# A change to a kernel

A Trainium2 kernel in raw Bass. Each change is traced through the code before it is run; then its result is given, and at the end why.

## The inputs

The reference program's inputs, by name, type and shape:

~~~text
x: float32 [16, 256, 256]
ctx_768: float32 [16, 77, 192]
mask_BxS2_bk0: bool [16, 77]
mask_BxS_bf1: bool [16, 256]
mask_BxS2_bf1: bool [16, 77]
L0_attn_W: float32 [256, 256]
L0_xattn_W_q: float32 [256, 512]
L0_xattn_W_k: float32 [192, 512]
L0_xattn_W_v: float32 [192, 512]
L0_xattn_W_o: float32 [512, 256]
L0_xattn_b_o: float32 [256]
L0_ffn_router_w: float32 [256, 8]
L0_ffn_router_b: float32 [8]
L0_ffn_W1: float32 [8, 256, 1024]
L0_ffn_b1: float32 [8, 1024]
L0_ffn_W2: float32 [8, 1024, 256]
L0_ffn_b2: float32 [8, 256]
L1_attn_ln1_g: float32 [256]
L1_attn_ln1_b: float32 [256]
L1_attn_ln2_g: float32 [256]
L1_attn_ln2_b: float32 [256]
L1_attn_time_mix_k: float32 [256]
L1_attn_time_mix_v: float32 [256]
L1_attn_time_mix_r: float32 [256]
L1_attn_time_decay: float32 [256]
L1_attn_time_first: float32 [256]
L1_attn_Wk: float32 [256, 256]
L1_attn_Wv: float32 [256, 256]
L1_attn_Wr: float32 [256, 256]
L1_attn_Wo: float32 [256, 256]
L1_attn_cmix_k: float32 [256]
L1_attn_cmix_r: float32 [256]
L1_attn_Wck: float32 [1024, 256]
L1_attn_Wcv: float32 [256, 1024]
L1_attn_Wcr: float32 [256, 256]
L1_xattn_Wq: float32 [256, 128]
L1_xattn_Wk: float32 [192, 128]
L1_xattn_Wv: float32 [192, 256]
L1_xattn_W_film_in: float32 [256, 512]
L1_xattn_b_film_in: float32 [512]
L1_xattn_W_film_out: float32 [256, 512]
L1_xattn_b_film_out: float32 [512]
L1_xattn_g_norm_in: float32 [256]
L1_xattn_b_norm_in: float32 [256]
L1_xattn_g_norm_out: float32 [256]
L1_xattn_b_norm_out: float32 [256]
L1_xattn_g_ffn: float32 [256]
L1_xattn_b_ffn: float32 [256]
L1_xattn_W1: float32 [256, 1024]
L1_xattn_b1: float32 [1024]
L1_xattn_W2: float32 [1024, 256]
L1_xattn_b2: float32 [256]
L1_xattn_log_dt: float32 [256]
L1_xattn_A_re: float32 [256, 64]
L1_xattn_A_im: float32 [256, 64]
L1_xattn_C_re: float32 [256, 64]
L1_xattn_C_im: float32 [256, 64]
L1_xattn_D_skip: float32 [256]
L1_xattn_mod_gate: float32 []
L1_ffn_weights: float32 [256, 256]
L1_ffn_scale: float32 [256]
L1_ffn_bias: float32 [256]
~~~

## The kernel

This version passes the check below. Parts that the changes do not touch are left out, as marked.

~~~python
from contextlib import ExitStack
import numpy as np
import concourse.bass as bass
from concourse import mybir
F32 = mybir.dt.float32
I32 = mybir.dt.int32
U32 = mybir.dt.uint32
U8 = mybir.dt.uint8
ALU = mybir.AluOpType
ACT = mybir.ActivationFunctionType
AX = mybir.AxisListType
P = 128
B, S, D = 16, 256, 256
KD = D // P
NT = B * S // P
# ... lines 16 to 22 left out
    engine.sem_inc(s["settled"], 1)
# ... lines 24 to 30 left out
def semaphores(nc, ctx, prefix, names):
    return groups(nc, ctx, (prefix, names))[0]
# ... lines 33 to 51 left out
        last = nc.vector.bn_stats(st[:, t, :], x)
# ... lines 53 to 56 left out
        last = nc.vector.bn_aggr(mv[:, t, :], st[:, t, :])
# ... lines 58 to 66 left out
def past(engine, sem, i):
    if i >= 0:
        engine.wait_ge(sem, i + 1)
def attention_and_router(nc, args, X, k, hot, xs_dram, chunks, cxT, cxU, sent, scattered):
    WINDOW, KEYS = 64, 192
    J, C, H, DH, E = 77, 192, 8, 64, 8
# ... lines 73 to 75 left out
    with ExitStack() as ctx:
        def sb(name, shape, dt=F32):
            return ctx.enter_context(nc.sbuf_tensor("A_" + name, shape, dt))
        def ps(name, shape):
            return ctx.enter_context(nc.psum_tensor("A_" + name, shape, F32))
# ... lines 81 to 84 left out
        rw, rb, number = sb("rw", [P, KD, E]), sb("rb", [P, E]), sb("number", [P, E])
# ... lines 86 to 119 left out
        def x_of(i):
            return X[:, 2 * i:2 * i + 2, :]
# ... lines 122 to 157 left out
        def _(pool):
# ... lines 159 to 173 left out
            def rstd(s, mv, var, out, i):
                pool.wait_ge(s["aggr"], i + 1)
                nc.gpsimd.tensor_scalar(var[:], mv[:, :, 1], EPS, None, ALU.add).then_inc(s["var"], 1)
                pool.wait_ge(s["var"], i + 1)
                nc.gpsimd.tensor_tensor(out[:], var[:], k["minus_half"][:], ALU.pow).then_inc(s["rstd"], 1)
# ... lines 179 to 212 left out
        def _(dve):
            ve = nc.vector
            def stats(s, st, mv, x, i):
                for t in range(2):
                    last = ve.bn_stats(st[:, t, :], x[:, t, :])
                last.then_inc(s["stats"], 1)
                dve.wait_ge(s["stats"], i + 1)
                for t in range(2):
                    last = ve.bn_aggr(mv[:, t, :], st[:, t, :])
                last.then_inc(s["aggr"], 1)
            def apply(s, mv, rs, x, h, i):
                dve.wait_ge(s["rstd"], i + 1)
                for t in range(2):
                    last = ve.tensor_scalar(h[:, t, :], x[:, t, :], mv[:, t, 0:1], rs[:, t:t + 1],
                                            ALU.subtract, ALU.mult)
                last.then_inc(s["h"], 1)
# ... lines 229 to 391 left out
        def _(act):
# ... lines 393 to 416 left out
            def values(i):
                act.wait_ge(b["v"], i // 2 + 1)
                for parity, bank in ((0, p_out[0:J, :]), (1, p_turn[0:J].rearrange("p a b -> p (a b)"))):
                    ac.activation(v[:, parity, :], bank, ACT.Copy).then_inc(b["vcopy"], 1)
            def turned_probs_A(i):
                act.wait_ge(a["prTp"], i + 1)
                ac.activation(prTA[:], p_A[:], ACT.Copy).then_inc(a["prT"], 1)
# ... lines 424 to 441 left out
            def turned_probs_B(i, t):
                act.wait_ge(b[f"T{t}"], i + 1)
                src = p_qa if t == 0 else p_s
                ac.activation(prTB[:, :, t, :], src[0:J].rearrange("j a (c q) -> j (a c) q", q=P),
                              ACT.Copy).then_inc(b[f"prT{t}"], 1)
# ... lines 447 to 456 left out
            ac.activation(cxe[:, :, 1, :], cx[:, :, P:C], ACT.Copy).then_inc(ld["cxe"], 1)
# ... lines 458 to 492 left out
        def _(pe):
            te = nc.tensor
# ... lines 495 to 547 left out
            def scores_A(i):
                pe.wait_ge(a["qT"], i + 1)
# ... lines 550 to 589 left out
            def attend_A(i):
                pe.wait_ge(a["prT"], i + 1)
                pe.wait_ge(a["qT"], i + 1)
# ... lines 593 to 649 left out
            for n in range(B + 4):
# ... lines 651 to 656 left out
                if n == 3:
                    pe.wait_ge(ld["rw"], 32)
# ... lines 659 to 699 left out
def place_rows(nc, args, hot, place, owner, source, W2, loaded, sent, E, BLOCKS):
    with ExitStack() as ctx:
        def sb(name, shape, dt=F32):
            return ctx.enter_context(nc.sbuf_tensor("R_" + name, shape, dt))
        tot, row = sb("tot", [P, E]), sb("row", [P, NT, E])
# ... lines 705 to 709 left out
        c = semaphores(nc, ctx, "Rc", "number counts step place owner")
# ... lines 711 to 755 left out
def expert_blocks(nc, args, k, owner, source, xs_dram, ys_dram, W2, loaded, scattered, E, F, BLOCKS, X, y, ahead, lw, folded_film,
# ... lines 757 to 759 left out
    with ExitStack() as ctx:
        def sb(name, shape, dt=F32):
            return ctx.enter_context(nc.sbuf_tensor("F_" + name, shape, dt))
        def ps(name, shape):
            return ctx.enter_context(nc.psum_tensor("F_" + name, shape, F32))
        xs, b1, b2 = sb("xs", [P, XB, D]), sb("b1", [P, 2, FB]), sb("b2", [P, 2, D])
        st, mv = sb("st", [P, 6]), sb("mv", [P, 2])
        var, rstd = sb("var", [P, 1]), sb("rstd", [P, 1])
# ... lines 768 to 777 left out
        gate = sb("gate", [P, 1])
# ... lines 779 to 790 left out
        row = spare[0:1, 3840:4864]
# ... lines 792 to 810 left out
        def _(sp):
# ... lines 812 to 847 left out
            def store_film():
                sp.wait_ge(c["row"], 1)
                sp.dma_start(folded_row, row).then_inc(c["out"], 16)
                sp.wait_ge(c["fold"], 1)
                sp.dma_start(folded_film, Wvf).then_inc(c["out"], 16)
            def turn_kernel():
# ... lines 854 to 861 left out
                sp.dma_start(KT, kdram.rearrange("(k p) d -> p k d", p=P)).then_inc(c["again"], 16)
# ... lines 863 to 909 left out
        def _(pool):
            for i in range(BLOCKS):
# ... lines 912 to 914 left out
                nc.gpsimd.tensor_tensor(rstd[:], var[:], k["minus_half"][:, 0:1], ALU.pow).then_inc(s["rstd"], 1)
        @block.vector
        def _(dve):
            ve = nc.vector
            def stats(i):
                dve.wait_ge(dma[f"xs{i % XB}"], 16 * (i // XB + 1))
                ve.bn_stats(st[:], xs[:, i % XB, :]).then_inc(s["stats"], 1)
                dve.wait_ge(s["stats"], i + 1)
                ve.bn_aggr(mv[:], st[:]).then_inc(s["aggr"], 1)
            def normalise(i):
                dve.wait_ge(s["rstd"], i + 1)
# ... lines 926 to 950 left out
            def fold_row():
# ... lines 952 to 958 left out
                ve.tensor_tensor(row[:, 0:D], row[:, 0:D], g_in[0:1, :], ALU.mult).then_inc(c["row"], 1)
# ... lines 960 to 1045 left out
            def add_skip():
                dve.wait_ge(c["again"], 16)
# ... lines 1048 to 1106 left out
        def _(act):
# ... lines 1108 to 1127 left out
            def keep_film(kb):
                act.wait_ge(c["vf"], kb + 1)
                nc.scalar.activation(Wvf[:, kb, :].rearrange("p (a f) -> p a f", a=2), p_k2, ACT.Copy,
                                     scale=gate[:, 0:1]).then_inc(c["copied"], 1)
# ... lines 1132 to 1154 left out
                    last = nc.tensor.transpose(p_hT[:, kb * P:(kb + 1) * P], h[:, kb * P:(kb + 1) * P], k["ident"][:])
# ... lines 1156 to 1225 left out
def latest(engine, *users):
    for sem, i in users:
        if 0 <= i < B:
            engine.wait_ge(sem, i + 1)
            return
def mixing_and_state_space(nc, args, k, place, ys_dram, cxT, cxU, out, ahead, lw, folded_film, folded_row, spectrum_in):
    J, C, H, DH, DM = 77, 192, 4, 32, 4 * D
# ... lines 1233 to 1238 stand in the diff
    ROWS = ("L1_xattn_g_norm_out", "L1_xattn_b_norm_out", "L1_xattn_b2", "L1_ffn_bias")
    with ExitStack() as ctx:
        def sb(name, shape, dt=F32):
            return ctx.enter_context(nc.sbuf_tensor("E_" + name, shape, dt))
        def ps(name, shape):
            return ctx.enter_context(nc.psum_tensor("E_" + name, shape, F32))
        w = {"sign": sb("sign", [P, KD, D]), "scale": sb("scale", [P, D]), "Wvf": sb("Wvf", [P, 2, 4 * D]),
             "VW": sb("VW", [J + 1, 4 * D])}
        fourier = {"fwd": sb("fwd", [P, 2 * P]), "spec": sb("spec", [P, 4, D])}
        inv, Wq, Wk = sb("inv", [P, 2, P]), sb("Wq", [P, KD, P]), sb("Wk", [P, 2, P])
# ... lines 1249 to 1254 stand in the diff
        rowb = {n: sb(n, [P, D]) for n in ROWS}
        col = {n: ahead[n] for n in COLUMNS}
# ... lines 1257 to 1259 left out
        X = sb("X", [P, 2 * RING, D])
# ... lines 1261 to 1267 left out
        L1, L2, LE, L3, L4, L6 = (norm(n) for n in ("1", "2", "E", "3", "4", "6"))
        v2D, rsD, v2E, rsE = (sb(n, [P, 2]) for n in ("v2D", "rs2D", "v2E", "rs2E"))
        hD, n1D, x1 = sb("hD", [P, 2, 2, D]), sb("n1D", [P, 2, D]), sb("x1", [P, 2, D])
        mix, mixB = sb("mix", [P, 3, KD, S]), sb("mixB", [P, 2, 3, KD, S])
        cmix, cmixB = sb("cmix", [P, 2, KD, S]), sb("cmixB", [P, 2, 2, KD, S])
        diff, ex4 = sb("diff", [P, KD, S]), sb("ex4", [P, 4, KD, S])
        val, gate = sb("val", [P, KD, S]), sb("gate_", [P, KD, S])
# ... lines 1275 to 1283 left out
        am, amT = sb("am", [P, 2, J]), sb("amT", [J + 1, S])
        fo, tB = sb("fo", [P, 2, D]), sb("tB", [P, 4, D])
        tA, tC, tD = sb("tA", [P, 4, D]), u[:], x1[:]
        n3, xb = sb("n3", [P, 2, D]), sb("xb", [P, 2, D])
        ob = tB[:, 0:2]
        p_T, p_Y = ps("pT", [P, 2, 256]), ps("pY", [P, 2, 256])
        p_K, p_U, p_S = ps("pK", [P, 4, 256]), ps("pU", [P, 4, 256]), ps("pS", [P, 2, 512])
        row = {n: rowb[n][:].unsqueeze(1).to_broadcast([P, 2, D]) for n in ROWS}
        d = semaphores(nc, ctx, "D", "init cols ag1 rs1 rsD h n1 T1 mA mB mix kp vp rp diff val gate r4 r123 ppn ex "
                       "num den inv rw state op x1 ag2 rs2 n2 xx1")
# ... lines 1294 to 1300 stand in the diff
        block = ctx.enter_context(nc.Block())
# ... lines 1302 to 1307 stand in the diff
            return p_U[:].rearrange("p q d -> p (q d)").rearrange("p (a f) -> p a f", a=2) if b % 2 else p_S[:]
        @block.sync
        def _(sp):
# ... lines 1311 to 1334 left out
            def load_context(j):
                if j >= 2:
                    sp.wait_ge(e["fp1"], j - 1)
                sp.dma_start(VW[j % 2][0:J, :], vw_dram[j % 2, J * (j // 2):J * (j // 2) + J]).then_inc(cw[f"vw{j % 2}"], 16)
# ... lines 1339 to 1344 left out
            load_context(0)
            load_context(1)
# ... lines 1347 to 1358 stand in the diff
            steps = 0
            def chained(instruction):
                nonlocal steps
                steps += 1
                instruction.then_inc(step["pool"], 1)
# ... lines 1364 to 1370 stand in the diff
                        out=X[:, n % (2 * RING), :], out_offset=None, in_=ys_dram,
                        in_offset=bass.IndirectOffsetOnAxis(ap=place[:, n:n + 1].bitcast(U32), axis=0)
                    ).then_inc(fet[f"x{t % RING}"], 16)
            def rstd(aggr, L, sem, i, users):
                pool.wait_ge(aggr, i + 1)
                for user in users:
                    past(pool, user, i - 1)
                chained(g.tensor_scalar(L["var"][:], L["mv"][:, :, 1], EPS, None, ALU.add))
                chained(g.tensor_scalar(L["nm"][:], L["mv"][:, :, 0], -1.0, None, ALU.mult))
                settled()
                chained(g.tensor_tensor(L["rs"][:], L["var"][:], k["minus_half"][:], ALU.pow))
                settled()
                g.tensor_tensor(L["nmr"][:], L["nm"][:], L["rs"][:], ALU.mult).then_inc(sem, 1)
# ... lines 1384 to 1400 left out
            def state(t):
# ... lines 1402 to 1411 left out
                g.tensor_tensor(aa[:], aa[:], ex4[:, 3], ALU.add).then_inc(d["state"], 1)
            def add_norm_bias(i):
                pool.wait_ge(e["h"], i + 1)
                pool.wait_ge(e["agE"], i + 1)
                g.tensor_tensor(x_of(i), x_of(i), row["L1_xattn_b_norm_out"], ALU.add).then_inc(f["Xb"], 1)
            def add_b2(i):
                pool.wait_ge(e["xt"], i + 1)
                past(pool, f["x"], i - 1)
                g.tensor_tensor(xb[:], fo[:], row["L1_xattn_b2"], ALU.add).then_inc(e["xb"], 1)
            def add_x1(t):
                pool.wait_ge(d["x1"], t + 1)
                pool.wait_ge(d["h"], t + 1)
                g.tensor_tensor(x_of(t), x_of(t), x1[:], ALU.add).then_inc(d["xx1"], 1)
# ... lines 1425 to 1430 stand in the diff
            g.memset(pp[:], -1e38).then_inc(d["init"], 1)
# ... lines 1432 to 1436 left out
            g.memset(amT[64:J + 1, :], 1.0).then_inc(d["init"], 1)
# ... lines 1438 to 1442 left out
                pool.wait_ge(d["init"], 7 + hd)
# ... lines 1444 to 1470 stand in the diff
        def _(dve):
            v = nc.vector
            steps = 0
            def chained(instruction):
                nonlocal steps
                steps += 1
                instruction.then_inc(step["dve"], 1)
            def settled():
                dve.wait_ge(step["dve"], steps)
            def stats(L, x, sem):
                for a in range(2):
                    last = v.bn_stats(L["st"][:, a, :], x[:, a, :])
                chained(last)
                settled()
                for a in range(2):
                    last = v.bn_aggr(L["mv"][:, a, :], L["st"][:, a, :])
                last.then_inc(sem, 1)
# ... lines 1488 to 1507 left out
            def stats_1(t):
                dve.wait_ge(fet[f"x{t % RING}"], 32 * (t // RING + 1))
                past(dve, d["rsD"], t - 1)
                stats(L1, x_of(t), d["ag1"])
            def add_mix(t):
                dve.wait_ge(d["mA"], t + 1)
                past(dve, d["mB"], t - 1)
                v.tensor_tensor(mix[:], mix[:], mixB[:, (t + 1) % 2], ALU.add).then_inc(d["mix"], 1)
            def difference(t):
# ... lines 1517 to 1519 left out
                v.tensor_tensor(diff[:], pp[:], p_K[:, 0:2], ALU.subtract).then_inc(d["diff"], 1)
            def new_maximum(t):
                dve.wait_ge(d["r4"], t + 1)
                dve.wait_ge(d["diff"], t + 1)
                v.tensor_tensor(pp[:], p_K[:, 0:2], ex4[:, 3], ALU.add).then_inc(d["ppn"], 1)
            def numerator(t):
# ... lines 1526 to 1529 left out
                v.tensor_tensor(num[:], ex4[:, 0], aa[:], ALU.mult).then_inc(d["num"], 1)
# ... lines 1531 to 1534 left out
            def denominator(t):
                settled()
                v.tensor_tensor(ex4[:, 0], ex4[:, 0], ex4[:, 1], ALU.add).then_inc(d["den"], 1)
            def invert(t):
                dve.wait_ge(d["den"], t + 1)
                v.reciprocal(ex4[:, 0], ex4[:, 0]).then_inc(d["inv"], 1)
            def gated(t):
# ... lines 1542 to 1544 left out
                dve.wait_ge(d["gate"], t + 1)
                v.scalar_tensor_tensor(out=num[:], in0=gate[:], scalar=1.0, in1=num[:], op0=ALU.add,
                                       op1=ALU.mult).then_inc(d["rw"], 1)
            def residual(t):
# ... lines 1549 to 1551 left out
                v.scalar_tensor_tensor(out=x1[:], in0=p_Y[:], scalar=0.5, in1=hD[:, t % 2], op0=ALU.mult,
                                       op1=ALU.add).then_inc(d["x1"], 1)
                dve.wait_ge(d["x1"], t + 1)
# ... lines 1555 to 1571 left out
            def keys(j):
                past(dve, e["sc"], j - 1)
                chained(v.tensor_scalar(vbias[:], vmask[:, j, :], 1.0, 1e30, ALU.subtract, ALU.mult))
                dve.wait_ge(e["qT"], j + 1)
# ... lines 1576 to 1616 left out
            def film(j, t):
# ... lines 1618 to 1620 left out
                chained(v.tensor_tensor(u[:, t, :], u[:, t, :], p_S[:, 0, 0:D], ALU.mult))
                settled()
                v.tensor_tensor(u[:, t, :], u[:, t, :], p_S[:, 0, D:2 * D], ALU.add).then_inc(e["u"], 1)
                dve.wait_ge(e[f"fo{t}"], j + 1)
                v.tensor_tensor(hE[:, j % 2, t, :], hE[:, j % 2, t, :], p_S[:, 1, D:2 * D], ALU.add).then_inc(e["hs"], 1)
            def spectrum(i):
# ... lines 1627 to 1633 stand in the diff
                    v.tensor_tensor(dst, p_U[:], fourier["spec"][:, part:part + 1, :].to_broadcast([P, 4, D]), ALU.mult)
                for part, dst in ((2, tC), (3, tD)):
# ... lines 1636 to 1638 left out
                if i >= LAST:
                    dve.wait_ge(e["tAB"], i + 1)
                    chained(v.tensor_tensor(tB[:, 2:4], tB[:, 2:4], tD, ALU.add))
                    chained(v.tensor_tensor(tA[:, 2:4], tA[:, 2:4], tC, ALU.add))
                    settled()
# ... lines 1644 to 1654 left out
            def add_network(p):
                dve.wait_ge(e["ffp"], 2 * p + 2)
                dve.wait_ge(e["xb"], p + 1)
                v.tensor_tensor(xb[:], p_Y[:], xb[:], ALU.add).then_inc(f["xf"], 1)
                dve.wait_ge(f["xf"], p + 1)
                stats(L4, xb, f["ag4"])
            def norm_out(p):
                dve.wait_ge(f["rs4"], p + 1)
                dve.wait_ge(f["Xb"], p + 1)
                gO = rowb["L1_xattn_g_norm_out"]
                for a in range(2):
                    chained(v.scalar_tensor_tensor(out=xb[:, a, :], in0=xb[:, a, :], scalar=L4["mv"][:, a, 0:1], in1=gO[:],
                                                   op0=ALU.subtract, op1=ALU.mult))
                for a in range(2):
                    dve.wait_ge(step["dve"], steps - 1 + a)
# ... lines 1670 to 1677 stand in the diff
                    dve.wait_ge(f["out"], 16 * p)
                v.tensor_tensor(ob, p_U[:, 2:4], row["L1_ffn_bias"], ALU.add).then_inc(f["z"], 1)
            def bounded(p):
                dve.wait_ge(f["z"], p + 1)
                chained(v.tensor_scalar(ob, ob, 100.0, -100.0, ALU.min, ALU.max))
                settled()
                v.tensor_tensor(ob, ob, x_of(p), ALU.add).then_inc(f["ob"], 1)
            def sign_and_scale():
                sign = w["sign"][:]
# ... lines 1687 to 1691 left out
                v.tensor_tensor(sign, sign, w["scale"][:].unsqueeze(1).to_broadcast([P, KD, D]),
                                ALU.mult).then_inc(f["sign"], 1)
# ... lines 1694 to 1699 left out
            for n in range(B + 4):
                t, c, j, i, p = n, n - 1, n - 2, n - 3, n - 4
                if n == 1:
                    dve.wait_ge(d["init"], 10)
# ... lines 1704 to 1717 stand in the diff
                    scores(j)
                if 0 <= c < B:
# ... lines 1720 to 1734 stand in the diff
                    gated(t)
                if 0 <= c < B:
# ... lines 1737 to 1744 left out
                    average(j)
                if t + 2 < B:
# ... lines 1747 to 1754 stand in the diff
                    keys(c)
        @block.scalar
        def _(act):
            a_ = nc.scalar
            steps = 0
            def chained(instruction):
                nonlocal steps
                steps += 1
                instruction.then_inc(step["act"], 1)
            def settled():
                act.wait_ge(step["act"], steps)
            def apply(L, x, y, sem):
                for a in range(2):
                    last = a_.activation(y[:, a, :], x[:, a, :], ACT.Identity, bias=L["nmr"][:, a:a + 1],
                                         scale=L["rs"][:, a:a + 1])
                last.then_inc(sem, 1)
            def again(h, y, r, sem):
# ... lines 1772 to 1802 left out
            def values(t):
# ... lines 1804 to 1806 left out
                a_.activation(val[:], p_K[:, 2:4], ACT.Copy).then_inc(d["val"], 1)
            def gates(t):
                act.wait_ge(d["rp"], t + 1)
                a_.activation(gate[:], p_Y[:], ACT.Tanh, scale=0.5).then_inc(d["gate"], 1)
# ... lines 1811 to 1823 left out
            def exps_D(t):
# ... lines 1825 to 1827 left out
                a_.activation(ex4[:], ex4[:], ACT.Exp, scale=-1.0).then_inc(d["ex"], 1)
# ... lines 1829 to 1832 left out
            def gate_channel(t):
                act.wait_ge(z["rr"], t + 1)
                past(act, z["x"], t - 1)
                a_.activation(gate2[:], p_Y[:], ACT.Tanh, scale=0.5).then_inc(z["gate2"], 1)
# ... lines 1837 to 1840 left out
            def square(t, half):
# ... lines 1842 to 1844 left out
                a_.activation(part, part, ACT.Square).then_inc(z[f"kk{half}"], 1)
# ... lines 1846 to 1855 left out
            def turned(sem, to, i):
                act.wait_ge(sem, i + 1)
                a_.activation(xT[:], p_T[:], ACT.Copy).then_inc(to, 1)
            def queries(j):
                act.wait_ge(e["qk"], j + 1)
                past(act, e["kTz"], j - 1)
                a_.activation(qkT[:], p_T[:].rearrange("p a q -> p (a q)")[:, 0:S + J], ACT.Copy).then_inc(e["qT"], 1)
# ... lines 1863 to 1869 left out
            def keep_context(*batches):
                for b in batches:
# ... lines 1872 to 1875 left out
                    a_.activation(held[0:count, b % 2, :].rearrange("j (a f) -> j a f", a=2), context_bank(b)[0:count],
                                  ACT.Copy).then_inc(e["vc"], 1)
            def average(j):
# ... lines 1879 to 1881 left out
                a_.activation(amT[0:J, :], p_T[0:J, 0, :], ACT.Copy).then_inc(e["amT"], 1)
            def film(j, t):
                past(act, e["xb"], j - 1)
                act.wait_ge(e[f"fp{t}"], j + 1)
                a_.activation(fo[:, t, :], p_S[:, 1, 0:D], ACT.Copy).then_inc(e[f"fo{t}"], 1)
# ... lines 1887 to 1895 left out
            def gelu(i, half):
                for bank in range(2):
                    act.wait_ge(e[f"gp{half}{bank}"], i + 1)
                    for q in (2 * bank, 2 * bank + 1):
                        fb = 4 * half + q
                        last = a_.activation(hid[:, fb, :], p_U[:, q, :], ACT.Gelu, bias=b1[:, fb:fb + 1])
                    last.then_inc(e[f"g{half}{bank}"], 1)
            def h_6(p):
                act.wait_ge(f["rs6"], p + 1)
# ... lines 1905 to 1910 stand in the diff
            n_1(0)
            act.wait_ge(d["cols"], 2)
# ... lines 1913 to 1916 left out
            for n in range(B + 4):
# ... lines 1918 to 1924 left out
                    gates(t)
                    falls(t)
# ... lines 1927 to 1938 stand in the diff
                if t + 1 < B:
# ... lines 1940 to 1956 left out
                if 0 <= i < B:
                    turned_3(i)
# ... lines 1959 to 1967 stand in the diff
                    average(j)
                if t < B:
# ... lines 1970 to 1985 left out
        def _(pe):
            te = nc.tensor
            def turn(x):
                for a in range(2):
                    for kb in range(KD):
                        last = te.transpose(p_T[:, kb, a * P:(a + 1) * P], x[:, a, kb * P:(kb + 1) * P], k["ident"][:])
                return last
            def rows_times(x, W, to):
                for a in range(2):
                    for kb in range(KD):
                        last = te.matmul(to[:, a, :], x[:, kb, a * P:(a + 1) * P], W[:, kb, :],
                                         start=kb == 0, stop=kb == KD - 1)
                return last
            def turn_1(n, t):
                pe.wait_ge(d["n1"], t + 1)
                latest(pe, (f["h6T"], n - 4), (z["cB"], n - 1), (d["mB"], n))
                turn(n1D).then_inc(d["T1"], 1)
            def mixed(m, to):
                for o in range(KD):
                    for kb in range(KD):
                        last = te.matmul(to[:, o, :], Wkvr[:, m, kb, o * P:(o + 1) * P], mix[:, m, kb, :],
                                         start=kb == 0, stop=kb == KD - 1)
                return last
            def keys_D(n, t):
                pe.wait_ge(d["mix"], t + 1)
                latest(pe, (z["rl10"], n - 2), (d["ppn"], n - 1))
                mixed(0, p_K[:, 0:2]).then_inc(d["kp"], 1)
            def values_D(n, t):
                latest(pe, (z["rl11"], n - 2), (d["val"], n - 1))
                mixed(1, p_K[:, 2:4]).then_inc(d["vp"], 1)
# ... lines 2016 to 2018 left out
            def out_product(n, t):
                pe.wait_ge(d["rw"], t + 1)
                latest(pe, (z["g2"], n - 1), (d["gate"], n))
                rows_times(num, Wo, p_Y).then_inc(d["op"], 1)
# ... lines 2023 to 2026 left out
            def receptance(n, c):
                pe.wait_ge(z["cmix"], c + 1)
                latest(pe, (d["gate"], n), (f["xf"], n - 4), (d["x1"], n - 1))
                rows_times(cmix[:, 1], Wcr, p_Y).then_inc(z["rr"], 1)
            def channel(n, c, half):
                for bank in range(2):
                    if half:
                        pe.wait_ge(z[f"rl0{bank}"], c + 1)
# ... lines 2035 to 2041 left out
                    last.then_inc(z[f"kkp{half}{bank}"], 1)
# ... lines 2043 to 2056 left out
            def queries_keys(j):
# ... lines 2058 to 2062 left out
                te.matmul(p_T[:, 1, 0:J], Wk[rows, 1, :], cxU[rows, j % 2, j // 2, :], start=False, stop=True).then_inc(e["qk"], 1)
            def scores(j):
                pe.wait_ge(e["qT"], j + 1)
# ... lines 2066 to 2092 left out
            def film(j, t):
                if t == 0:
                    pe.wait_ge(e["amT"], j + 1)
# ... lines 2096 to 2110 left out
            def inverse(n, i):
                pe.wait_ge(e["Y"], 2 * i + 2)
                latest(pe, (z["gate2"], n - 1), (d["gate"], n), (f["xf"], n - 4))
                for a in range(2):
                    for part in range(2):
                        last = te.matmul(p_Y[:, a, :], inv[:, part, :], tA[:, 2 * a + part, :],
                                         start=part == 0, stop=part == 1)
                last.then_inc(e["yp"], 1)
            def turn_3(n, i):
                pe.wait_ge(e["n3"], i + 1)
                latest(pe, (d["mB"], n + 1), (f["h6T"], n - 4), (z["cB"], n - 1))
                turn(n3).then_inc(e["T3"], 1)
            def hidden(i, half):
                if not half:
                    pe.wait_ge(e["n3T"], i + 1)
                    pe.wait_ge(e["tAB"], i + 1)
# ... lines 2127 to 2133 stand in the diff
                        for kb in range(KD):
                            last = te.matmul(p_U[:, q, :], W1[:, kb, fb * P:(fb + 1) * P], xT[:, kb, :],
                                             start=kb == 0, stop=kb == KD - 1)
                    last.then_inc(e[f"gp{half}{bank}"], 1)
            def network(n, i, a, first, end):
                if a == 0:
                    latest(pe, (d["x1"], n), (z["g2"], n - 1), (e["Yr"], n - 3))
                for fb in range(first, end):
                    if a == 0 and fb % 2 == 0:
                        pe.wait_ge(e[f"g{fb // 4}{fb // 2 % 2}"], i + 1)
                    last = te.matmul(p_Y[:, a, :], hid[:, fb, a * P:(a + 1) * P], W2[:, fb, :],
# ... lines 2145 to 2147 left out
            def turn_6(n, p):
                pe.wait_ge(f["h6"], p + 1)
                latest(pe, (z["cB"], n - 1), (e["qT"], n - 2), (e["amT"], n - 3), (e["n3T"], n - 4))
                turn(n3).then_inc(f["T6"], 1)
            def project(n, p):
# ... lines 2153 to 2158 stand in the diff
            pe.wait_ge(lw["kvr"], 48)
            for n in range(B + 4):
# ... lines 2161 to 2164 left out
                if n == 4:
                    pe.wait_ge(f["sign"], 1)
# ... lines 2167 to 2175 left out
                    receptance_D(n, t)
                if n == 0:
# ... lines 2178 to 2195 stand in the diff
                if n == 1:
                    context(8)
# ... lines 2198 to 2209 left out
                    out_product(n, t)
                if n == 0:
# ... lines 2212 to 2225 stand in the diff
                    film(j, 0)
# ... lines 2227 to 2230 left out
def build(nc, args, out):
    E, F = 8, 1024
    BLOCKS = (B * S + E * (P - 1)) // P
    FB = F // P
    with ExitStack() as ctx:
        def sb(name, shape, dt=F32):
            return ctx.enter_context(nc.sbuf_tensor(name, shape, dt))
        k = {"ident": sb("ident", [P, P]), "zero": sb("zero", [P, P]), "minus_half": sb("minus_half", [P, 2])}
# ... lines 2239 to 2244 left out
        lw = semaphores(nc, ctx, "Lw", "kvr columns masks rows first second third")
# ... lines 2246 to 2250 left out
        with ExitStack() as early:
# ... lines 2252 to 2255 left out
            sent = {"ones": early.enter_context(nc.sbuf_tensor("C_ones", [P, P], F32)),
                    "seen": seen,
                    "rank": early.enter_context(nc.sbuf_tensor("C_rank", [P, NT], F32))}
            loaded = list(semaphores(nc, early, "C", " ".join(f"w{e}" for e in range(E))).values())
            scattered = semaphores(nc, early, "Cx", "scattered")["scattered"]
# ... lines 2261 to 2298 left out
~~~

## The check

Each version is built for the chip and then run in the instruction-level simulator with its race detector on. The run must end, and the outputs must be finite and agree with the reference within bounds. A version can fail by a data race, a semaphore race, a deadlock, NaN or inf, wrong values, a read of memory that it has not written, or a refusal by the build. The simulator fills memory that was never written with NaN and refuses most reads of bytes that still belong to an earlier tile.

## Change 1, to the kernel above

~~~diff
--- before.py
+++ after.py
@@ -1233,6 +1233,7 @@
     FB = DM // P
     RING = 8
     LAST = B - 3
+    HELD = 4
     ROWS_OF_PARITY = B // 2 * J
     TILES = 2 * -(-ROWS_OF_PARITY // P)
     TAKEN = float(np.float32(-3e38))
@@ -1249,6 +1250,7 @@
         W1, W2 = sb("W1", [P, KD, DM]), sb("W2", [P, FB, D])
         held = W2[:].rearrange("p f d -> p (f d)").rearrange("p (s f) -> p s f", s=2)
         VW = (w["VW"][:], w["Wvf"][0:J + 1, 0, :])
+        held_x = nc.dram_tensor("held_x", (RING - HELD, S, D), F32).ap()
         vw_dram = nc.dram_tensor("context_film", (2, ROWS_OF_PARITY, 4 * D), F32).ap()
         Wkvr, Wo = ahead["Wkvr"], sb("Wo", [P, KD, D])
         Wck, Wcv, Wcr = sb("Wck", [P, KD, DM]), sb("Wcv", [P, FB, D]), sb("Wcr", [P, KD, D])
@@ -1294,7 +1296,8 @@
         z = semaphores(nc, ctx, "Dc", "T2 cA cB cmix rr gate2 kkp00 kkp01 kkp10 kkp11 rl00 rl01 rl10 rl11 kk0 kk1 vv0 vv g2 x")
         e = semaphores(nc, ctx, "E", "agE rsE rsE2 h n1 Th hT qk qT kTz scp sc nmx ex am amp amT vcp vc fp0 fp1 u hs "
                        "fo0 fo1 Up tAB Y yp Yr xt ag3 rs3 n3 T3 n3T gp00 gp01 gp10 gp11 g00 g01 g10 g11 ffp xb")
-        f = semaphores(nc, ctx, "Ef", "sign xf ag4 rs4 Xb x ag6 rs6 h6 T6 h6T zp z ob out")
+        f = semaphores(nc, ctx, "Ef", "sign xf ag4 rs4 Xb x ag6 rs6 h6 T6 h6T zp z ob out "
+                       "spilled again out0 out1 out2 out3")
         step = semaphores(nc, ctx, "Es", "dve pool act masks")
         cw = semaphores(nc, ctx, "Ec", "kept0 kept1 vw0 vw1 wide")
         fet = semaphores(nc, ctx, "Ex", " ".join(f"x{n}" for n in range(RING)))
@@ -1302,6 +1305,14 @@
         def x_of(t):
             a = 2 * (t % RING)
             return X[:, a:a + 2, :]
+        def last_x(q):
+            return x_of(q) if q >= RING else mixB[:, (q - HELD) // 3, (q - HELD) % 3]
+        def last_h(q):
+            return hD[:, q % 2]
+        def last_hT(q):
+            return (val, gate)[q % 2]
+        def last_out(q):
+            return ex4[:, q % 4]
         def context_rows(b):
             return slice(P * (b // 2), min(P * (b // 2) + P, ROWS_OF_PARITY))
         def context_bank(b):
@@ -1347,12 +1358,25 @@
             sp.dma_start(W2[:], args["L1_xattn_W2"].rearrange("(k p) o -> p k o", p=P)).then_inc(cw["wide"], 16)
             load_context(2)
             load_context(3)
-            for p in range(B):
-                sp.wait_ge(f["ob"], p + 1)
-                sp.dma_start(out[p].rearrange("(s p) d -> p s d", p=P), ob).then_inc(f["out"], 16)
-                if p + 4 < B:
-                    load_context(p + 4)
-            sp.wait_ge(f["out"], 16 * B)
+            for p in range(B - 4):
+                if p < HELD:
+                    sp.wait_ge(f["ob"], p + 1)
+                    sp.dma_start(out[p].rearrange("(s p) d -> p s d", p=P), ob).then_inc(f["out"], 16)
+                elif p < RING:
+                    sp.wait_ge(f["x"], p + 1)
+                    sp.dma_start(held_x[p - HELD].rearrange("(s p) d -> p s d", p=P), x_of(p)).then_inc(f["spilled"], 16)
+                load_context(p + 4)
+            sp.wait_ge(f["spilled"], 16 * (RING - HELD))
+            sp.wait_ge(d["mix"], B)
+            sp.wait_ge(d["mB"], B)
+            for q in range(HELD, RING):
+                sp.dma_start(last_x(q), held_x[q - HELD].rearrange("(s p) d -> p s d", p=P)).then_inc(f["again"], 16)
+            for q in range(HELD, B):
+                sp.wait_ge(f["ob"], q + 1)
+                sp.dma_start(out[q].rearrange("(s p) d -> p s d", p=P), last_out(q)).then_inc(f[f"out{q % 4}"], 16)
+            sp.wait_ge(f["out"], 16 * HELD)
+            for m in range(4):
+                sp.wait_ge(f[f"out{m}"], 16 * ((B - HELD) // 4))
         @block.gpsimd
         def _(pool):
             g = nc.gpsimd
@@ -1364,7 +1388,10 @@
             def settled():
                 pool.wait_ge(step["pool"], steps)
             def gather(t):
-                past(pool, f["ob"], t - RING)
+                if t - RING < HELD:
+                    past(pool, f["ob"], t - RING)
+                else:
+                    pool.wait_ge(f["spilled"], 16 * (t - RING - HELD + 1))
                 for a in range(2):
                     n = 2 * t + a
                     g.indirect_dma_start(
@@ -1425,6 +1452,8 @@
             def first(t):
                 rstd(d["ag1"], L1, d["rs1"], t, (d["h"],))
                 twice(L1, v2D, rsD, d["rsD"], t, (d["n1"],))
+            def last_rstd(q):
+                rstd(f["ag6"], L6, f["rs6"], q, (f["h6"],))
             gather(0)
             for x in (aa[:], bb[:], mixB[:, 1]):
                 g.memset(x, 0.0).then_inc(d["init"], 1)
@@ -1444,27 +1473,46 @@
             first(1)
             for n in range(B + 4):
                 t, c, i, p = n, n - 1, n - 3, n - 4
+                if n == B + 3:
+                    last_rstd(B - 2)
                 if 0 <= p < B:
                     rstd(f["ag4"], L4, f["rs4"], p, (f["x"],))
                 if n + 3 < B:
                     gather(n + 3)
-                if 0 <= p < B:
-                    rstd(f["ag6"], L6, f["rs6"], p, (f["h6"],))
+                if 0 <= p < HELD:
+                    last_rstd(p)
+                if n == B + 1:
+                    last_rstd(6)
+                if n == B + 2:
+                    last_rstd(8)
+                if n == B + 3:
+                    last_rstd(B - 1)
                 if 0 <= i < LAST:
                     spectrum(i)
                 if 0 <= i < B:
                     rstd(e["ag3"], L3, e["rs3"], i, (e["n3"],))
+                if n == B + 2:
+                    last_rstd(9)
                 if t < B:
                     state(t)
                 if 0 <= i < B:
                     add_norm_bias(i)
                     add_b2(i)
+                if n == B:
+                    last_rstd(4)
+                if n == B + 1:
+                    last_rstd(7)
+                if n == B + 2:
+                    for q in range(10, 14):
+                        last_rstd(q)
                 if 0 <= c < B:
                     rstd(e["agE"], LE, e["rsE"], c, (e["h"],))
                     twice(LE, v2E, rsE, e["rsE2"], c, (e["n1"],))
                 if t < B:
                     rstd(d["ag2"], L2, d["rs2"], t, (d["n2"],))
                     add_x1(t)
+                if n == B:
+                    last_rstd(5)
                 if t + 2 < B:
                     first(t + 2)
         @block.vector
@@ -1627,7 +1675,7 @@
                 dve.wait_ge(e["Up"], i + 1)
                 past(dve, e["yp"], i - 1)
                 if i >= 2:
-                    dve.wait_ge(f["out"], 16 * (i - 1))
+                    dve.wait_ge(f["out"], 16 * min(i - 1, HELD))
                 past(dve, d["xx1"], min(i + 2, B - 1))
                 past(dve, d["n2"], min(i + 2, B - 1))
                 for part, dst in ((0, tA[:]), (1, tB[:])):
@@ -1670,8 +1718,29 @@
                     last = v.scalar_tensor_tensor(out=x_of(p)[:, a, :], in0=xb[:, a, :], scalar=L4["rs"][:, a:a + 1],
                                                   in1=x_of(p)[:, a, :], op0=ALU.mult, op1=ALU.add)
                 last.then_inc(f["x"], 1)
-                dve.wait_ge(f["x"], p + 1)
-                stats(L6, x_of(p), f["ag6"])
+            def last_stats(q):
+                dve.wait_ge(f["x"], q + 1)
+                past(dve, f["rs6"], q - 1)
+                if HELD <= q < RING:
+                    dve.wait_ge(f["again"], 16 * (RING - HELD))
+                stats(L6, x_of(q) if q < HELD else last_x(q), f["ag6"])
+            def last_output(q):
+                dve.wait_ge(f["zp"], q + 1)
+                if q < HELD + 4:
+                    dve.wait_ge(d["state"], B)
+                    dve.wait_ge(d["rw"], B)
+                else:
+                    dve.wait_ge(f[f"out{q % 4}"], 16 * ((q - HELD) // 4))
+                y = last_out(q)
+                v.tensor_tensor(y, p_K[:, 2:4], row["L1_ffn_bias"], ALU.add).then_inc(f["z"], 1)
+                dve.wait_ge(f["z"], q + 1)
+                chained(v.tensor_scalar(y, y, 100.0, -100.0, ALU.min, ALU.max))
+                settled()
+                v.tensor_tensor(y, y, last_x(q), ALU.add).then_inc(f["ob"], 1)
+            def last_step(q):
+                if q - 3 >= HELD:
+                    last_output(q - 3)
+                last_stats(q)
             def output(p):
                 dve.wait_ge(f["zp"], p + 1)
                 if p:
@@ -1704,14 +1773,25 @@
                 if n == 3:
                     sign_and_scale()
                     dve.wait_ge(lw["third"], 64)
+                if n == B + 3:
+                    last_output(11)
+                    last_stats(14)
                 if 0 <= p < B:
                     add_network(p)
+                if n == B + 3:
+                    last_output(12)
                 if 0 <= i < B:
                     film(i, 1)
                 if t < B:
                     difference(t)
                 if 0 <= p < B:
                     norm_out(p)
+                if 0 <= p < HELD:
+                    last_stats(p)
+                if n == B + 3:
+                    last_stats(15)
+                    for q in (13, 14, 15):
+                        last_output(q)
                 if t < B:
                     new_maximum(t)
                 if 0 <= j < B:
@@ -1720,15 +1800,24 @@
                     add_channel_mix(c)
                 if 0 <= i < B:
                     spectrum(i)
+                if n == B + 1:
+                    last_step(6)
+                if n == B + 2:
+                    last_step(8)
                 if 0 <= j < B:
                     take(j, 0)
                     take(j, 1)
                 if 0 <= i < B:
                     scale_out(i)
+                if n == B + 2:
+                    for q in range(9, 14):
+                        last_step(q)
                 if t < B:
                     numerator(t)
-                if 0 <= p < B:
+                if 0 <= p < HELD:
                     output(p)
+                if n == B:
+                    last_step(4)
                 if t < B:
                     denominator(t)
                     invert(t)
@@ -1747,8 +1836,12 @@
                     stats_1(t + 2)
                 if t + 1 < B:
                     add_mix(t + 1)
-                if 0 <= p < B:
+                if 0 <= p < HELD:
                     bounded(p)
+                if n == B:
+                    last_step(5)
+                if n == B + 1:
+                    last_step(7)
                 if 0 <= j < B:
                     film(j, 0)
                 if 0 <= c < B:
@@ -1905,6 +1998,26 @@
                 past(act, e["T3"], p)
                 past(act, f["T6"], p - 1)
                 apply(L6, x_of(p), n3, f["h6"])
+            def last_turned(q):
+                act.wait_ge(f["T6"], q + 1)
+                if q < HELD + 2:
+                    act.wait_ge(d["state"], B)
+                    act.wait_ge(d["rw"], B)
+                else:
+                    act.wait_ge(f["zp"], q - 1)
+                a_.activation(last_hT(q)[:], p_K[:, 0:2], ACT.Copy).then_inc(f["h6T"], 1)
+            def last_norm(q):
+                act.wait_ge(f["rs6"], q + 1)
+                if q < HELD + 2:
+                    act.wait_ge(d["x1"], B)
+                else:
+                    act.wait_ge(f["T6"], q - 1)
+                apply(L6, last_x(q), last_h(q), f["h6"])
+            def last_step(q):
+                if q - 2 >= HELD:
+                    last_turned(q - 2)
+                if q - 1 >= HELD:
+                    last_norm(q - 1)
             act.wait_ge(lw["columns"], 16 * (len(COLUMNS) + 3))
             a_.activation(decay[:], col["time_decay"][:], ACT.Exp).then_inc(d["cols"], 1)
             h_1(0)
@@ -1927,12 +2040,25 @@
                 if 0 <= c < B:
                     channel_mixes_B(c)
                     gate_channel(c)
-                if 0 <= p < B:
+                if 0 <= p < HELD:
                     h_6(p)
+                if n == B + 1:
+                    last_step(6)
+                if n == B + 2:
+                    last_step(8)
+                    last_step(9)
+                if n == B + 3:
+                    last_turned(12)
+                    last_norm(13)
+                    last_turned(13)
+                    last_norm(14)
+                    last_turned(14)
+                    last_norm(15)
+                    last_turned(15)
                 if 0 <= c < B:
                     rectify(c, 0, 0)
                     rectify(c, 0, 1)
-                if 0 <= p < B:
+                if 0 <= p < HELD:
                     turned(f["T6"], f["h6T"], p)
                 if t < B:
                     exps_D(t)
@@ -1959,9 +2085,18 @@
                 if 0 <= j < B:
                     exps_E(j)
                     n_E(j)
+                if n == B + 2:
+                    last_step(10)
                 if 0 <= i < B:
                     gelu(i, 0)
                     gelu(i, 1)
+                if n == B:
+                    last_step(5)
+                if n == B + 1:
+                    last_step(7)
+                if n == B + 2:
+                    for q in (11, 12, 13):
+                        last_step(q)
                 if 0 <= c < B:
                     h_E(c)
                 if 0 <= j < B:
@@ -2127,7 +2262,7 @@
                 for bank in range(2):
                     if half:
                         pe.wait_ge(e[f"g0{bank}"], i + 1)
-                    elif bank:
+                    elif bank and i - 1 < HELD:
                         past(pe, f["z"], i - 1)
                     for q in (2 * bank, 2 * bank + 1):
                         fb = 4 * half + q
@@ -2153,6 +2288,28 @@
                 pe.wait_ge(f["h6T"], p + 1)
                 latest(pe, (e["tAB"], n - 3), (e["g11"], n - 4))
                 rows_times(xT, w["sign"], p_U[:, 2:4]).then_inc(f["zp"], 1)
+            def last_turn(q):
+                pe.wait_ge(f["h6"], q + 1)
+                if q == HELD:
+                    pe.wait_ge(z["rl10"], B)
+                else:
+                    pe.wait_ge(f["h6T"], q)
+                for a in range(2):
+                    for kb in range(KD):
+                        last = te.transpose(p_K[:, kb, a * P:(a + 1) * P], last_h(q)[:, a, kb * P:(kb + 1) * P], k["ident"][:])
+                last.then_inc(f["T6"], 1)
+            def last_project(q):
+                pe.wait_ge(f["h6T"], q + 1)
+                if q == HELD:
+                    pe.wait_ge(z["rl11"], B)
+                else:
+                    pe.wait_ge(f["z"], q)
+                rows_times(last_hT(q), w["sign"], p_K[:, 2:4]).then_inc(f["zp"], 1)
+            def last_step(q):
+                if q - 2 >= HELD:
+                    last_project(q - 2)
+                if q - 1 >= HELD:
+                    last_turn(q - 1)
             pe.wait_ge(lw["second"], 16)
             context(0, 1)
             turn_1(-1, 0)
@@ -2178,18 +2335,24 @@
                     context(2, 3)
                 if 0 <= i < B:
                     forward(i)
+                if n == B + 1:
+                    last_step(6)
+                if n == B + 2:
+                    last_step(8)
                 if 0 <= c < B:
                     receptance(n, c)
                     channel(n, c, 0)
-                if 0 <= p < B:
+                if 0 <= p < HELD:
                     turn_6(n, p)
                 if 0 <= c < B:
                     channel(n, c, 1)
                 if 0 <= i < B:
                     inverse(n, i)
+                if n == B + 2:
+                    last_step(9)
                 if t + 1 < B:
                     turn_1(n, t + 1)
-                if 0 <= p < B:
+                if 0 <= p < HELD:
                     project(n, p)
                 if n == 0:
                     context(4, 5)
@@ -2212,14 +2375,34 @@
                     context(6, 7)
                 if n == 1:
                     context(9)
+                if n == B + 2:
+                    last_step(10)
                 if 0 <= i < B:
                     hidden(i, 1)
+                    if n == B + 2:
+                        last_step(11)
                     network(n, i, 0, 0, FB)
+                    if n == B + 2:
+                        last_step(12)
                     network(n, i, 1, 0, FB // 2)
                 if 0 <= j < B:
                     turn_average(n, j)
                 if 0 <= i < B:
                     network(n, i, 1, FB // 2, FB)
+                if n == B:
+                    last_step(5)
+                if n == B + 1:
+                    last_step(7)
+                if n == B + 2:
+                    last_step(13)
+                if n == B + 3:
+                    last_project(12)
+                    last_turn(13)
+                    last_project(13)
+                    last_turn(14)
+                    last_project(14)
+                    last_turn(15)
+                    last_project(15)
                 if 0 <= c < B:
                     turn_E(n, c)
                 if 0 <= j < B:
~~~

### Trace

1. Hunks in order.
   - `HELD = 4`; DRAM `held_x` [4, 256, 256]; semaphores `spilled again out0..out3`.
   - Helpers `last_x` (X ring or mixB), `last_h` (hD), `last_hT` (val/gate), `last_out` (ex4).
   - Sync: outputs for p<4, spills for p=4..7, context loads 4..15, reload, then outputs 4..15 by parity of four.
   - Pool: `gather` waits on `spilled` from t=12; `rstd` on L6 is kept at p<4 and moved to n=16..19 for the rest.
   - Vector: `spectrum` caps its `f["out"]` wait at 64; `last_stats` and `last_output` (p_K bank 1) are added, and `output`/`bounded` run only for p<4.
   - Scalar: `last_turned` (p_K bank 0 to val/gate) and `last_norm`; `h_6` and `turned(f["T6"], f["h6T"], p)` run only for p<4.
   - PE: the `hidden` wait on z holds only for i-1<4; `last_turn` and `last_project` are added; `turn_6` and `project` run only for p<4.

2. Reload shapes. `last_x(4..6)` is mixB[:, 0, 0..2] and `last_x(7)` is mixB[:, 1, 0], each [P, 2, 256], the same shape as x. The reload waits for `d["mix"]` ≥ 16 and `d["mB"]` ≥ 16, and `last_stats` waits for `f["again"]` ≥ 64, the sum of all four reloads. The bytes are written before they are read, and no partial sum can pass 64.

3. X ring. Gather t=8..11 overwrites slots 0..3 behind ob ≥ t-7, as before. Gather t=12..15 overwrites slots 4..7 behind `spilled` ≥ 16, 32, 48, 64. Tokens 8..15 then stay in the ring, so `last_x(q)` = `x_of(q)` for q ≥ 8 is right.

4. Is each `spilled` count unambiguous? Spill 4 needs x ≥ 5 and spill 5 needs x ≥ 6. `norm_out(5)` needs rs4 ≥ 6, which pool produces at n=9 before `gather(12)` waits for 16. Nothing printed makes spill 5 wait for spill 4 to land. The Trainium skill's DMA page says that two DMAs in flight on one semaphore can fill each other's count. This is a possible semaphore race at n=9, provided the loop gets that far.

5. PSUM in the tail. p_K is [P, 4, 256] fp32, two banks. `last_turn` writes bank 0 after `rl10` ≥ 16 or after h6T ≥ q (the previous Scalar read). `last_project` writes bank 1 after `rl11` ≥ 16 or z ≥ q (the previous Vector read). The scalar reader of bank 0 and the vector reader of bank 1 do not share a bank.

6. Reused SBUF. `last_turned(q)` for q ≥ 6 waits for zp ≥ q-1, which is project q-2, the last reader of that val/gate. `last_norm(q)` waits for T6 ≥ q-1, the last reader of that hD half. `last_output(q)` for q ≥ 8 waits for 16*((q-4)//4) on its own semaphore: q=8 waits for 16 on out0, which is the store of q=4. Engine and memory are legal: fp32 PSUM reads on ScalarE and VectorE, transposes into PSUM.

7. Tail order, n=16: vector `last_stats(4)` gives ag6=5, pool `last_rstd(4)` gives rs6=5, scalar `last_norm(4)` gives h6=5, PE `last_turn(4)` gives T6=5. At n=17 scalar `last_step(6)` runs `last_turned(4)`, which gives h6T=5. So the fifth increment of `f["h6T"]` comes only at n=17, behind PE's own n=16 work.

8. Who else waits on the counters that are now late? For `f["ob"]`: gather (changed) and sync. For `f["z"]`: `hidden`, guarded by i-1<4, so at most z ≥ 4. For `f["out"]`: capped at 64, which four stores reach. For `f["T6"]` and `f["h6"]`: the printed waits in `h_6` and `turn_6` lie under p<4. For `f["h6T"]`: `turn_1` and `turn_3` name it inside `latest`, and no hunk touches them.

9. Run `latest` by hand. It waits on the first pair with 0 <= i < B, `engine.wait_ge(sem, i + 1)`, and returns. `turn_1(n, t)` has `latest(pe, (f["h6T"], n - 4), (z["cB"], n - 1), (d["mB"], n))`.
   - n=0: -4 is out, -1 is out, so it waits for mB ≥ 1.
   - n=4: index 0, h6T ≥ 1. `turned(..., 0)` runs on scalar at n=4; fine.
   - n=7: index 3, h6T ≥ 4. `turned(..., 3)` runs at n=7; fine.
   - n=8: index 4, h6T ≥ 5. The call sits under `if t + 1 < B`, true for t=8, so PE issues this wait.

10. Can h6T reach 5 there? Scalar at n=8 has p=4, and `if 0 <= p < HELD` is false, so `turned` is skipped. The next producer is `last_turned(4)` at n=17, which needs T6 ≥ 5. That comes from `last_turn(4)` on PE at n=16, behind the blocked wait of n=8 in PE's stream. PE waits for scalar, and scalar waits for PE: a cycle.

11. Could scalar still run ahead to n=17 without PE? Even then `last_turned(4)` waits on T6 ≥ 5, which only the stopped PE can supply. No schedule escapes. `turn_3` has the same defect at n=15: (mB, 16) is out of range, so it asks for h6T ≥ 12.

12. Does the possible race of step 4 come first? Spill 5 needs x ≥ 6, so `add_network(5)`, which waits for ffp ≥ 12. `network` for i=5 is issued on PE at n=8 after `turn_1`, so it never runs. The second spill is never issued, and the ambiguous count is not reached.

13. Weighing: the memory reuse in the tail is guarded, and the shared `spilled` count is a second fault that lies behind the first. The certain fault is the unchanged h6T entry in `latest`, which stops PE at n=8 on every schedule. The expected failure is a deadlock, with PE at `turn_1(8, 9)` waiting for h6T ≥ 5 while the count stands at 4.

Verdict before the run: it deadlocks (chance of passing: 3 in 100).

### Result

The version deadlocked.

~~~text
DeadlockException: Deadlock detected!
simulate(): machine quiescent with 13 timeline(s) still parked — deadlock:
  Core 0: PE waits for ACT, ACT waits for PE.
  Core 0: PE is stuck at I-21454 (Matmult, kernel.py:2126): Ef_h6T (Sem215) is 4 and must be >= 5. ACT I-20089 (Activation, kernel.py:2008) would add 1, but comes 738 instructions after I-19070, where ACT is stuck; 11 more instructions would add to it.
  Core 0: ACT is stuck at I-19070 (EventSemaphore, just before kernel.py:1871): D_T1 (Sem114) is 9 and must be >= 10. PE I-21457 (Matmult, kernel.py:2126) would add 1, but comes 3 instructions after I-21454, where PE is stuck; 6 more instructions would add to it.
  Core 0: SP is stuck at I-12906 (DMACopy, kernel.py:1349): E_fp1 (Sem179) is 6 and must be >= 7. PE I-21551 (Matmult, kernel.py:2235) would add 1, but comes 81 instructions after I-21454, where PE is stuck; 9 more instructions would add to it.
  Core 0: PL is stuck at I-13702 (EventSemaphore, just before kernel.py:1405): E_agE (Sem159) is 7 and must be >= 8. DVE I-16005 (BNStatsAggregate, kernel.py:1534) would add 1, but comes 7 instructions after I-15995, where DVE is stuck; 8 more instructions would add to it.
  Core 0: DVE is stuck at I
~~~

## Trying a fix

Steps 9 to 11: `turn_1` at n=8 asks `Ef_h6T` for 5 at 4, while ACT, short of `D_T1` 10, cannot reach `last_turned(4)`. `turn_3` repeats the slip. At n=17 and 18 it then gets qT or amT. Step 4's shared `spilled` count needs ordered spills.

~~~diff
--- before.py
+++ after.py
@@ -1365,4 +1365,6 @@
                 elif p < RING:
                     sp.wait_ge(f["x"], p + 1)
+                    if p > HELD:
+                        sp.wait_ge(f["spilled"], 16 * (p - HELD))
                     sp.dma_start(held_x[p - HELD].rearrange("(s p) d -> p s d", p=P), x_of(p)).then_inc(f["spilled"], 16)
                 load_context(p + 4)
@@ -2134,5 +2136,5 @@
             def turn_1(n, t):
                 pe.wait_ge(d["n1"], t + 1)
-                latest(pe, (f["h6T"], n - 4), (z["cB"], n - 1), (d["mB"], n))
+                latest(pe, (f["h6T"], n - 4 if n - 4 < HELD else B), (z["cB"], n - 1), (d["mB"], n))
                 turn(n1D).then_inc(d["T1"], 1)
             def mixed(m, to):
@@ -2254,5 +2256,6 @@
             def turn_3(n, i):
                 pe.wait_ge(e["n3"], i + 1)
-                latest(pe, (d["mB"], n + 1), (f["h6T"], n - 4), (z["cB"], n - 1))
+                latest(pe, (d["mB"], n + 1), (f["h6T"], n - 4 if n - 4 < HELD else B), (z["cB"], n - 1),
+                       (e["qT"], n - 2), (e["amT"], n - 3))
                 turn(n3).then_inc(e["T3"], 1)
             def hidden(i, half):
~~~

From n=8 `turn_1` waits for `cB` of the same pass, and `turn_3` for `cB`, then qT or amT once channel mixing ends; all have producers ahead of the wait. Each later spill starts after the counted one landed, so `spilled` is unambiguous. The risk is a left-out line that still expects late h6T, T6 or zp, or a tail overlap that the deadlock hid. The printed tail counts agree, which makes a pass more likely than not. Chance of passing: 75 in 100.

The patched version passed the check.

The pass confirms that the deadlock is gone and that nothing behind it trips the check; the patched version was not run on a chip. This cures the fault. The added `qT` and `amT` pairs and the ordered spills were not tested alone, so neither is proven necessary. In `turn_3` the `h6T` pair is now dead: `mB` covers n up to 14. So the sentence before the run, that `turn_3` waits for `cB` from n=8, is too wide: it waits for `mB` at n=8 to 14, for `cB` only at n=15 and 16, for `qT` at n=17 and for `amT` at n=18. The lines that raise `cB`, and the calls that place some of the producers of `qT` and `amT`, are left out, so that these producers come ahead of the waits rests on the pass and not on the printed code. Given up: spills 5 to 7, and the context loads behind them, wait for the previous spill to land.

## Why change 1 failed

The rule that decides: a wait that comes before its own producer in a cycle of engines can never be met. It comes from the code and the message. Before the change `turned` ran for every p at iteration n, and that protected these lines. Batches from 4 on are turned in `p_K`, not `p_T`, so the old wait protected nothing there. A chip would hang too: the Trainium skill's page on debugging hangs lists unsatisfiable semaphore waits as a cause.

The trace in hindsight. The forecast of a deadlock was right, and steps 9 and 10 decided it. The message also counts 11 further increments after the next, which makes the 12 of batches 4 to 15.

Step 12 is supported as well: SP stands at `E_fp1` ≥ 7, which is `load_context(8)`, after spill 4 and before spill 5. The second fault of step 4 was therefore not reached, and no run shows it by itself. The patched version keeps one `spilled` count but starts each later spill only after the earlier ones have landed. An increment ordered after those that a wait counted is safe, so `gather` cannot pass on a mixed count. The pass also fits the tail reuse closed in steps 5 and 6.

To carry over. When a producer of a counting semaphore is moved to later loop trips, list every wait on it, including those issued through a helper such as `latest`, and recompute the value each asks for at the first trip past the new bound.
